# A change to a kernel

A Trainium2 kernel in raw Bass. Each change is traced through the code before it is run; then its result is given, and at the end why.

## The inputs

From the reference program:

~~~python
kernel_name = 'mk_seq_preln_d1_jaxref_r4_0ed402'
~~~

The reference program's inputs, by name, type and shape:

~~~text
L0_attn_x: float32 [4, 1024, 256]
L0_attn_Wq: float32 [256, 256]
L0_attn_bq: float32 [256]
L0_attn_Wk: float32 [256, 256]
L0_attn_bk: float32 [256]
L0_attn_Wv: float32 [256, 256]
L0_attn_bv: float32 [256]
L0_attn_Wo: float32 [256, 256]
L0_attn_bo: float32 [256]
L0_ffn_norm_weight: float32 [256]
L0_ffn_gate_weight: bfloat16 [8, 256]
L0_ffn_gate_bias: bfloat16 [8]
L0_ffn_mlp1_weight: bfloat16 [8, 512, 256]
L0_ffn_mlp1_bias: bfloat16 [8, 512]
L0_ffn_mlp2_weight: bfloat16 [8, 256, 256]
L0_ffn_mlp2_bias: bfloat16 [8, 256]
~~~

## The kernel

This version passes the check below. Parts that the changes do not touch are left out, as marked.

~~~python
from contextlib import ExitStack
import concourse.bass as bass
from concourse import mybir
FP32 = mybir.dt.float32
FP32R = mybir.dt.float32r
BF16 = mybir.dt.bfloat16
INT32 = mybir.dt.int32
ALU = mybir.AluOpType
ACT = mybir.ActivationFunctionType
AX_X = mybir.AxisListType.X
P = 128
B, L, E = 4, 1024, 256
H, HD = 16, 16
NE, TOPK, FI = 8, 2, 256
LIMIT, ALPHA, EPS = 7.0, 1.702, 1e-5
CT = E // P
TT = L // P
HG = 4
NG = H // HG
KT = L // P
STEPS = NG * KT
C = 512
NCH = L // C
TC = C // P
NF = 2 * NE
SROWS = 6 * HD
MROWS = 2
VW = HD + 1
SCALE = HD ** -0.5
SAFE_SCORE = 60.0
Q_PARTS = (0, 0, 0, 1, 1, 2)
K_PARTS = (0, 1, 2, 0, 1, 0)
def looped(value):
    return not isinstance(value, int)
def block_kernel(nc, x, wqk, bqk, wv, bv, wo, bo, nw, gate, gate_b, w1, b1, w2, b2, rope, ident_in, heads_in, rank_in,
                 out, safe_score=SAFE_SCORE):
    PREP = {}
    POST = {}
    EXPERTS = {}
    def place(table, step, half, *stages):
        table.setdefault((step, half), []).extend(stages)
    place(PREP, 0, 0, ("x_in", 0))
    place(PREP, 1, 0, ("stats1", 0))
    place(PREP, 1, 1, ("rstd1", 0))
    place(PREP, 2, 1, ("xn", 0))
    place(PREP, 3, 1, ("xT", 0))
    place(PREP, 4, 0, ("xT", 1))
    for a, t in enumerate((5, 8, 11, 15)):
        place(PREP, t, 0, ("qk", a))
        place(PREP, t, 1, ("rope", a))
        place(PREP, t + 2, 0, ("part1", a))
        place(PREP, t + 2, 1, ("length", a))
        place(PREP, t + 3, 0, ("part2", a))
        place(PREP, t + 3, 1, ("part3", a))
    place(PREP, 18, 0, ("v", 0))
    place(PREP, 21, 0, ("v", 1))
    place(PREP, 19, 1, ("guard", 0))
    place(POST, 0, 1, ("x1_in", 0))
    place(POST, 2, 0, ("x1_b", 0))
    place(POST, 6, 0, ("wo", 0))
    place(POST, 7, 0, ("wo", 1))
    place(POST, 8, 0, ("stats2", 0))
    place(POST, 8, 1, ("rstd2", 0))
    place(POST, 9, 1, ("xc", 0))
    place(POST, 10, 0, ("ss", 0))
    place(POST, 10, 1, ("ms", 0))
    place(POST, 11, 0, ("rrms", 0))
    place(POST, 11, 1, ("nf", 0))
    place(POST, 12, 0, ("nfT", 0))
    place(POST, 12, 1, ("logits", 0))
    place(POST, 13, 0, ("gates1", 0))
    place(POST, 13, 1, ("etop", 0))
    place(POST, 14, 0, ("gates2", 0))
    place(POST, 16, 0, ("combT", 0))
    place(POST, 16, 1, ("b2", 0))
    place(POST, 17, 0, ("b2", 1))
    FFN0, LAG = 13, 4
    for f in range(NF + LAG):
        step = FFN0 + f * 3 // 2
        if f >= LAG:
            place(EXPERTS, step, 0, ("down", f - LAG))
        if 1 <= f <= NF:
            place(EXPERTS, step, 0, ("tanh", f - 1))
            place(EXPERTS, step, 1, ("hidden", f - 1))
        if f < NF:
            place(EXPERTS, step, 1, ("up", f))
    FINAL = step
    place(EXPERTS, FINAL, 1, ("final", 0))
    FILLS = ("xT", "qk", "v", "length", "wo", "nfT", "logits", "combT", "b2")
    PREP_FILLS = sum(st in FILLS for l in PREP.values() for st, _ in l)
    POST_FILLS = sum(st in FILLS for l in POST.values() for st, _ in l)
    class Beside:
        def at(self, base, b, n, prep, post):
            self.n, self.last = base, None
            if looped(base) or base:
                for step in range(STEPS):
                    for half in range(2):
                        for _ in self.stages(b, n, step, half, prep, post, False):
                            pass
                self.n = base
        def stages(self, b, n, step, place, prep, post, late):
            todo = []
            after, before, before2 = (b + 1, n), ((b, n - 1) if n else (b - 1, NCH - 1)), (b - 1, n)
            if late:
                todo += [(st, a, before2) for st, a in EXPERTS.get((step + STEPS, place), [])]
            if prep:
                todo += [(st, a, after) for st, a in PREP.get((step, place), [])]
            if post:
                todo += [(st, a, before) for st, a in POST.get((step, place), [])]
                todo += [(st, a, before) for st, a in EXPERTS.get((step, place), [])]
            for st, a, (batch, chunk) in todo:
                k = (self.n, self.last)
                if st in FILLS:
                    self.n, self.last = self.n + 1, (st, a, NCH * batch + chunk)
                yield st, a, batch, chunk, k
    ctx = ExitStack()
    with ctx:
        def sb(name, shape, dt):
            return ctx.enter_context(nc.sbuf_tensor(name, shape, dt))
        def ps(name, shape, dt):
            return ctx.enter_context(nc.psum_tensor(name, shape, dt))
        def sem(name):
            return ctx.enter_context(nc.semaphore(name))
        def scratch(name, shape, dt):
            return nc.dram_tensor(name, shape, dt, kind="Internal").ap()
        qk_scr = scratch("qk_scr", (B, 2, 3, E, L), BF16)
        m_scr = scratch("m_scr", (B, MROWS, H, L), BF16)
        o_scr = scratch("o_scr", (B * NCH, NG, P, C), FP32)
        rec_scr = scratch("rec_scr", (B * NCH, NG, HG, C), FP32)
        wqk_sb = sb("wqk_sb", [P, CT, 2 * E], FP32)
        bqk_sb = sb("bqk_sb", [P, 4], FP32)
        wv_sb = sb("wv_sb", [P, CT, E], FP32)
        bv_sb = sb("bv_sb", [P, E], FP32)
# ... lines 134 to 150 left out
        X = sb("X", [P, TC, E], FP32)
        xn = sb("xn", [P, TC, E], FP32)
        xnT = sb("xnT", [P, CT, C], FP32)
        qb = sb("qb", [P, 2, C], FP32)
# ... lines 155 to 159 left out
        V = sb("V", [P, KT, H, VW], FP32)
# ... lines 161 to 163 left out
        O = sb("O", [P, 2, C], FP32)
# ... lines 165 to 170 left out
        X1s = sb("X1s", [P, 2, TC, E], FP32)
        xc = sb("xc", [P, 2, TC, E], BF16)
        nf = sb("nf", [P, TC, E], BF16)
        x2b = sb("x2b", [P, TC, E], BF16)
        nfT = sb("nfT", [P, CT, C], BF16)
        acc = sb("acc", [P, TC, E], FP32)
        combT = sb("combT", [NE, C], FP32)
        W1 = sb("W1", [P, 2, CT, 2 * FI], BF16)
        W2b = sb("W2b", [P, 2, CT * E], BF16)
# ... lines 180 to 187 left out
        mv1, mv2 = sb("mv1", [P, TC, 2], FP32), sb("mv2", [P, TC, 2], FP32)
        var1, rstd1, var2, rstd2, ss, ms, rrms, top1, top2, pickm, dtop, etop, w_1, w_2 = (
            sb(n, [P, TC], FP32) for n in ("var1", "rstd1", "var2", "rstd2", "ss", "ms", "rrms", "top1", "top2",
                                           "pickm", "dtop", "etop", "w_1", "w_2"))
        sqs = sb("sqs", [P, E], FP32)
        nsq = sb("nsq", [P, 2, 4], FP32)
# ... lines 194 to 200 left out
        S = ps("S", [P, 2, 2 * C], FP32)
        OP = ps("OP", [P, C], FP32)
        A = ps("A", [P, C], FP32)
        BB = ps("BB", [P, C], FP32)
        D = ps("D", [P, C], FP32)
# ... lines 206 to 211 left out
        scr_w = [sem("scr_w0"), sem("scr_w1")]
        nrm_red, nsq_s, nsqa_s, bound_s, flag_s = (sem(n) for n in ("nrm_red", "nsq_s", "nsqa_s", "bound_s", "flag_s"))
        vn_s, v_s = sem("vn_s"), sem("v_s")
        ex_ld = [sem("ex_ld0"), sem("ex_ld1")]
# ... lines 216 to 218 left out
        o_ev, o_w, o_r, sum_r, rec_s, rec_w, rec_r, on_s = (
            sem(n) for n in ("o_ev", "o_w", "o_r", "sum_r", "rec_s", "rec_w", "rec_r", "on_s"))
        x1_ld, x1_b, x1_s, stat2, aggr2, var2_s, rstd2_s, xc_s, ss_s, ms_s, rrms_s, nf_s, nfT_s = (
            sem(n) for n in ("x1_ld", "x1_b", "x1_s", "stat2", "aggr2", "var2_s", "rstd2_s", "xc_s", "ss_s", "ms_s",
                             "rrms_s", "nf_s", "nfT_s"))
        gating, dtop_s, etop_s, comb_s, combT_s, acc_s = (
# ... lines 225 to 229 left out
        N_LOADS = 16
        N_CONST_SET = 10
        STACK = 16 * (2 * len(Q_PARTS) + 1)
        EX_STACK = 16 * 2 * len(Q_PARTS)
        GATES1, GATING = 13, 18
        PAIRS = 2 * STEPS
        x_v = x.rearrange("b (n t p) c -> (b n) p t c", p=P, t=TC)
        out_v = out.rearrange("b (n t p) c -> (b n) p t c", p=P, t=TC)
        def wait_apart(engine, *waits):
            for signal, value in waits:
                engine.wait_ge(signal, value)
                engine.sem_inc(passed, 1)
        FILLED0 = NCH * PREP_FILLS
        FILLED1 = FILLED0 + NCH * PREP_FILLS + POST_FILLS
        LOOP_FILLS = NCH * (PREP_FILLS + POST_FILLS)
        FILLED3 = FILLED1 + 2 * LOOP_FILLS
        FILLED4 = FILLED3 + NCH * POST_FILLS
        def run(engine, beside, stage, attend, start, turn):
            beside.at(0, 0, 0, False, False)
            for n in range(NCH):
                for step in range(STEPS):
                    for place in range(2):
                        for now in beside.stages(-1, n, step, place, True, False, False):
                            stage(*now)
            start()
            turn(0)
            def body(b, prep, base):
                beside.at(base, b - 1, NCH - 1, True, looped(b) or b >= 1)
                for n in range(NCH):
                    w = NCH * b + n
                    for s in range(STEPS):
                        def aside(place):
                            for now in beside.stages(b, n, s, place, prep, looped(b) or w >= 1, looped(b) or w >= 2):
                                stage(*now)
                        attend(b, n, s, prep, aside)
                if prep:
                    turn(b + 1)
# ... lines 267 to 270 left out
            beside.at(FILLED4, B - 1, NCH - 1, False, True)
            for step in range(FINAL + 1):
                for place in range(2):
                    attend(B, 0, step, False, None, place)
                    left = (B, 0, step, place, False, True, True) if step < STEPS else (B, 1, step - STEPS, place, False, False, True)
                    for now in beside.stages(*left):
                        stage(*now)
        block = ctx.enter_context(nc.Block())
        @block.sync
        def _(sp):
            loads = (
                (wqk_sb[:, :, :], wqk.rearrange("(c p) n -> p c n", p=P)), (bqk_sb[:, :], bqk),
                (wv_sb[:, :, :], wv.rearrange("(c p) n -> p c n", p=P)), (bv_sb[:, :], bv[None, :].to_broadcast([P, E])),
                (wo_sb[:, :, :], wo.rearrange("(c p) n -> p c n", p=P)), (bo_sb[:, :], bo[None, :].to_broadcast([P, E])),
                (nw_sb[:, :], nw[None, :].to_broadcast([P, E])),
                (gate_sb[:, :, :], gate.rearrange("(c p) n -> p c n", p=P)),
                (gate_b_sb[:, :], gate_b[None, :].to_broadcast([P, NE])),
                (b1_sb[:, :, :, :], b1), (b2_sb[:, :], b2), (cos_sb[:, :], rope[0]), (sin_sb[:, :], rope[1]),
                (ident[:, :], ident_in), (rank[:, :], rank_in[None, :].to_broadcast([P, NE])), (same_head_f[:, :], heads_in),
            )
            assert len(loads) == N_LOADS
            def stack(b, n, g, signal, shifts):
                for blk, (qp, kp) in enumerate(zip(Q_PARTS, K_PARTS)):
                    rows, ch = slice(HD * blk, HD * (blk + 1)), slice(HG * HD * g, HG * HD * (g + 1))
                    sp.dma_start(Qs[rows, g % 2, :, :],
                                 qk_scr[b, 0, qp, ch, C * n:C * (n + 1)].rearrange("(j d) t -> d j t", d=HD)).then_inc(signal, 16)
                    sp.dma_start(Ks[rows, g % 2, :, :],
                                 qk_scr[b, 1, kp, ch, :].rearrange("(j d) t -> d j t", d=HD)).then_inc(signal, 16)
                if shifts:
                    sp.dma_start(Qs[SROWS:SROWS + MROWS, g % 2, :, :],
                                 m_scr[b, :, HG * g:HG * (g + 1), C * n:C * (n + 1)]).then_inc(signal, 16)
            def flag_of(b):
                return sp.value_load(exact_flag[0:1, bass.ds(b, 1)], min_val=0, max_val=1)
            def stage(st, a, bb, n, filling):
                k = filling[0]
                u = NCH * bb + n
                if st == "x_in":
                    if looped(u) or u >= 1:
                        sp.wait_ge(xn_s, TC * u)
                    sp.dma_start(X[:, :, :], x_v[bass.ds(u, 1)].rearrange("o p t c -> (o p) t c")).then_inc(x_ld, 16)
                elif st == "part3":
                    sp.wait_ge(qk_p3, 4 * u + a + 1)
                    sp.dma_start(qk_scr[bb, a // 2, :, P * (a % 2):P * (a % 2 + 1), C * n:C * (n + 1)]
                                 .rearrange("a p t -> p a t"), parts[:, a % 2, :, :]).then_inc(scr_w[a % 2], 16)
                elif st == "x1_in":
                    if looped(bb) or bb:
                        sp.wait_ge(acc_s, 2 * u)
                    sp.dma_start(X1s[:, n, :, :], x_v[bass.ds(u, 1)].rearrange("o p t c -> (o p) t c")).then_inc(x1_ld, 16)
                elif st == "up":
                    e, it = divmod(a, 2)
                    if it == 1 and e + 2 < NE:
                        wait_apart(sp, (m1_mm, 4 * NE * u + 4 * (e + 1)), (w2_s, NE * u + e + 1))
                        load_expert(e + 2)
                    if a == NF - 1:
                        wait_apart(sp, (m1_mm, 4 * NE * (u + 1)), (w2_s, NE * (u + 1)))
                        load_expert(0)
                        load_expert(1)
                elif st == "final":
                    sp.wait_ge(x2_s, 2 * (u + 1))
                    sp.dma_start(out_v[bass.ds(u, 1)].rearrange("o p t c -> (o p) t c"), acc[:, :, :]).then_inc(out_w, 16)
            def load_expert(e):
                sp.dma_start(W1[:, e % 2, :, :], w1[e]).then_inc(w1_ld[e % 2], 16)
                sp.dma_start(W2b[:, e % 2, :], w2[e]).then_inc(w2_ld[e % 2], 16)
            def output_way(b, n, g, kt, place):
                u = NCH * b + n
                G = NG * u + g
# ... lines 337 to 339 left out
                if (kt, place) == (1, 1):
                    wait_apart(sp, (o_w, 16 * (G + 1)))
                    for j in range(HG):
                        r = 32 * j + HD
                        sp.dma_start(sums_c[32 * j:32 * (j + 1), :],
                                     o_scr[bass.ds(u, 1), g, r:r + 1, :].rearrange("o h (j t) -> (o h j) t", t=16)).then_inc(sum_r, 16)
                    if g == 0 and (looped(u) or u >= 1):
                        wait_apart(sp, (x1_s, 2 * u))
                    for j in range(HG):
# ... lines 349 to 354 left out
                if (kt, place) == (4, 0):
                    wait_apart(sp, (rec_w, 16 * (G + 1)))
                    if g % 2 == 0 and (looped(u) or u >= 1 or g):
                        wait_apart(sp, (on_s, 2 * u + g // 2))
                    for j in range(HG):
# ... lines 360 to 363 left out
            def attend(b, n, s, prep, aside, place=None):
                g, kt = divmod(s, KT)
                for pl in range(2) if place is None else (place,):
                    if not (isinstance(b, int) and b == 0 and n == 0 and g == 0) and s < STEPS:
                        if g:
                            output_way(b, n, g - 1, kt, pl) if b is not B or g == 0 else None
# ... lines 370 to 373 left out
                    if aside is not None:
                        aside(pl)
                if aside is not None and kt == KT - 1:
                    done = 2 * KT * (NG * (NCH * b + n) + g + 1)
                    if g < 2 or n == 0:
# ... lines 379 to 384 left out
            def start():
                for slot in range(2):
                    load_expert(slot)
            def turn(b):
                wait_apart(sp, (scr_w[0], 64 * (b + 1)), (scr_w[1], 64 * (b + 1)), (flag_s, b + 1), (m_zero, 16 * B))
                with sp.If(flag_of(b) > 0):
                    if not (isinstance(b, int) and b == 0):
                        wait_apart(sp, (s_done, NCH * PAIRS * b))
                    for n in range(NCH):
# ... lines 394 to 420 left out
        def _(pe):
            mm = nc.tensor.matmul
            def read_of(st, a, u):
                return {"xT": (xnT_s, 2 * u + a + 1), "qk": (qk_b, 4 * u + a + 1), "length": (nrm_red, 4 * u + a + 1),
                        "v": (vn_s, 2 * u + a + 1), "wo": (x1_s, 2 * u + a + 1), "nfT": (nfT_s, u + 1),
                        "logits": (gating, GATING * u + 1), "combT": (combT_s, u + 1), "b2": (acc_s, 2 * u + a + 1)}[st]
            def stage(st, a, bb, n, filling):
# ... lines 428 to 436 left out
                elif st == "qk":
# ... lines 438 to 440 left out
                    last.then_inc(d_full, 1)
                elif st == "length":
                    pe.wait_ge(qk_sq, 4 * u + a + 1)
                    mm(D[:, :], same_head[:, :], sq[:, :], start=True, stop=True).then_inc(d_full, 1)
                elif st == "v":
# ... lines 446 to 449 left out
                    last.then_inc(d_full, 1)
                elif st == "wo":
                    pe.wait_ge(on_s, 2 * (u + 1))
                    for t in range(2):
# ... lines 454 to 457 left out
                    last.then_inc(d_full, 1)
                elif st == "nfT":
                    pe.wait_ge(nf_s, TC * (u + 1))
                    for c in range(CT):
                        for t in range(TC):
                            last = nc.tensor.transpose(D[:, :].bitcast(BF16)[:, C * c + P * t:C * c + P * (t + 1)],
                                                       nf[:, t, P * c:P * (c + 1)], identb[:, :])
                    last.then_inc(d_full, 1)
                elif st == "logits":
                    pe.wait_ge(nfT_s, u + 1)
                    for t in range(TC):
                        for c in range(CT):
                            last = mm(D[:, NE * t:NE * (t + 1)], nfT[:, c, P * t:P * (t + 1)], gate_sb[:, c, :],
                                      start=c == 0, stop=c == CT - 1)
                    last.then_inc(d_full, 1)
                elif st == "combT":
                    pe.wait_ge(comb_s, 3 * (u + 1))
                    for t in range(TC):
                        last = nc.tensor.transpose(D[0:NE, P * t:P * (t + 1)], comb[:, t, :], ident[:, :])
                    last.then_inc(d_full, 1)
                elif st == "b2":
                    pe.wait_ge(combT_s, u + 1)
                    for t in range(2):
                        tok = P * (2 * a + t)
                        last = mm(D[:, E * t:E * (t + 1)], combT[:, tok:tok + P], b2f[:, :], start=True, stop=True)
                    last.then_inc(d_full, 1)
                elif st == "up":
                    expert_up(a, u)
                elif st == "down":
                    expert_down(a, u)
            def expert_up(f, u):
                e, it = divmod(f, 2)
                if it == 0:
                    pe.wait_ge(w1_ld[e % 2], 16 * (4 * u + e // 2 + 1))
                if f == 0:
                    pe.wait_ge(nfT_s, u + 1)
                if f >= LAG:
                    pe.wait_ge(m2_ev, 2 * (NF * u + f - LAG + 1))
                elif f:
                    pe.wait_ge(g_s, NF * u + f)
                for gl, bank in ((0, A), (1, BB)):
                    if gl and f:
                        pe.wait_ge(l_s, NF * u + f)
                    for c in range(CT):
                        last = mm(bank[:, :], W1[:, e % 2, c, FI * gl + P * it:FI * gl + P * (it + 1)], nfT[:, c, :],
                                  start=c == 0, stop=c == CT - 1)
                    last.then_inc(m1_mm, 1)
            def expert_down(m, u):
                e, hh = divmod(m, 2)
                if hh == 0:
                    pe.wait_ge(lo_s, NF * u + m + 2)
                    pe.wait_ge(w2_s, NE * u + e + 1)
                if m + LAG <= NF:
                    pe.wait_ge(g_s, NF * u + m + LAG)
                else:
                    pe.wait_ge(m2_ev, 2 * (NF * u + m))
                for q in range(2):
                    tok = P * (2 * hh + q)
# ... lines 516 to 520 left out
            def scores(b, n, s, j2):
                g, kt = divmod(s, KT)
                u = NCH * b + n
                if j2 == 0 and kt == 0:
                    pe.wait_ge(st_ld[g % 2], STACK * (2 * u + g // 2 + 1))
                if s or n or looped(b) or b:
                    pe.wait_ge(exp_done, PAIRS * u + 2 * s + j2 - 1)
                for i in range(2):
                    j = 2 * j2 + i
                    last = mm(S[:, j2, C * i:C * (i + 1)], Ks[0:SROWS + MROWS, g % 2, j, P * kt:P * (kt + 1)],
                              Qs[0:SROWS + MROWS, g % 2, j, :], start=True, stop=True)
                last.then_inc(s_done, 1)
            def values(b, n, s):
                g, kt = divmod(s, KT)
                u = NCH * b + n
                pe.wait_ge(exp_done, PAIRS * u + 2 * (s + 1))
                if n == 0 and g == 0:
                    pe.wait_ge(v_s, KT * b + kt + 1)
                if kt == 0 and (g or n or looped(b) or b):
                    pe.wait_ge(o_ev, NG * u + g)
                for j in range(HG):
                    last = mm(OP[32 * j:32 * j + VW, :], V[:, kt, HG * g + j, :], probs[:, s % 2, C * j:C * (j + 1)],
                              start=kt == 0, stop=kt == KT - 1)
                last.then_inc(av_done, 1)
            def attend(b, n, s, prep, aside, place=None):
                if aside is None:
                    return
                after = (b, n, s + 1) if s + 1 < STEPS else (b, n + 1, 0) if n + 1 < NCH else None
                if after:
                    scores(*after, 0)
                aside(0)
                if after:
                    scores(*after, 1)
                values(b, n, s)
                aside(1)
            def turn(b):
                wait_apart(pe, (flag_s, b + 1))
                flag = pe.value_load(exact_flag[0:1, bass.ds(b, 1)], min_val=0, max_val=1)
                with pe.If(flag > 0):
                    if not (isinstance(b, int) and b == 0):
                        wait_apart(pe, (exp_done, NCH * PAIRS * b))
                    for n in range(NCH):
# ... lines 563 to 577 left out
                    wait_apart(pe, (m_set, 2 * (b + 1)))
                with pe.If(flag < 1):
                    pe.sem_inc(ex_mm, 128)
                    pe.sem_inc(ex_t, 1)
# ... lines 582 to 587 left out
        def _(act):
            def stage(st, a, bb, n, filling):
                k = filling[0]
                u = NCH * bb + n
                if st == "xT" and a == 0:
                    act.wait_ge(d_full, k + 1)
                    nc.scalar.copy(xnT[:, 0, :], D[:, :]).then_inc(xnT_s, 1)
                elif st == "qk":
                    act.wait_ge(d_full, k + 1)
                    if looped(u) or u or a >= 2:
                        act.wait_ge(qk_sw, 4 * u + a - 1)
                        act.wait_ge(qk_cos, 4 * u + a - 1)
                    nc.scalar.activation(qb[:, a % 2, :], D[:, :], ACT.Identity, bias=bqk_sb[:, a:a + 1]).then_inc(qk_b, 1)
                elif st == "part1":
                    act.wait_ge(qk_rot, 4 * u + a + 1)
                    if looped(u) or u or a >= 2:
                        act.wait_ge(scr_w[a % 2], 32 * u + 16 * (a // 2))
                    nc.scalar.copy(parts[:, a % 2, 0, :], rot[:, a % 2, :]).then_inc(qk_p1, 1)
                    if looped(u) or u or a:
                        act.wait_ge(nrm_red, 4 * u + a)
                    nc.scalar.activation(sq[:, :], rot[:, a % 2, :], ACT.Square).then_inc(qk_sq, 1)
                elif st == "part2":
                    act.wait_ge(qk_r1, 4 * u + a + 1)
                    nc.scalar.copy(parts[:, a % 2, 1, :], sw[:, a % 2, :]).then_inc(qk_p2, 1)
                elif st == "ss":
                    for t in range(TC):
                        act.wait_ge(xc_s, TC * u + t + 1)
                        if t:
                            act.wait_ge(ss_s, TC * u + t)
                        nc.scalar.activation(sqs[:, :], xc[:, n, t, :], ACT.Square, accum_out=ss[:, t:t + 1]).then_inc(ss_s, 1)
                elif st == "nfT":
                    act.wait_ge(d_full, k + 1)
                    nc.scalar.copy(nfT[:, :, :].rearrange("p c t -> p (c t)"), D[:, :].bitcast(BF16)).then_inc(nfT_s, 1)
                elif st == "etop":
                    act.wait_ge(dtop_s, u + 1)
                    nc.scalar.activation(etop[:, :], dtop[:, :], ACT.Exp).then_inc(etop_s, 1)
                elif st == "tanh":
                    act.wait_ge(g_s, NF * u + a + 1)
                    if looped(u) or u or a >= 2:
                        act.wait_ge(act_s, NF * u + a - 1)
                    nc.scalar.activation(th_sb[:, a % 2, :], g_sb[:, a % 2, :], ACT.Tanh, scale=ALPHA / 2).then_inc(th_s, 1)
            def exps(b, n, s, j2):
                u = NCH * b + n
                act.wait_ge(s_done, PAIRS * u + 2 * s + j2 + 1)
                if j2 == 0 and (s >= 2 or n or looped(b) or b):
                    act.wait_ge(av_done, STEPS * u + s - 1)
                nc.scalar.activation(probs[:, s % 2, 2 * C * j2:2 * C * (j2 + 1)], S[:, j2, :], ACT.Exp,
                                     scale=SCALE).then_inc(exp_done, 1)
            def attend(b, n, s, prep, aside, place=None):
                if aside is None:
                    return
                if n == 0 and s == 0:
                    exps(b, 0, 0, 0)
                    exps(b, 0, 0, 1)
# ... lines 642 to 651 left out
        def _(pool):
            tt = nc.gpsimd.tensor_tensor
            def stage(st, a, bb, n, filling):
                k = filling[0]
                u = NCH * bb + n
                if st == "rstd1":
                    pool.wait_ge(var1_s, u + 1)
                    tt(rstd1[:, :], var1[:, :], half_pow[:, :], ALU.pow).then_inc(rstd1_s, 1)
                elif st == "rope":
                    cols, q = slice(C * n, C * (n + 1)), a % 2
                    pool.wait_ge(qk_b, 4 * u + a + 1)
# ... lines 663 to 670 left out
                    tt(rot[:, q, :], rot[:, q, :], sw[:, q, :], ALU.add).then_inc(qk_rot, 1)
                elif st == "length":
                    pool.wait_ge(qk_p1, 4 * u + a + 1)
                    tt(sw[:, a % 2, :], rot[:, a % 2, :], parts[:, a % 2, 0, :], ALU.subtract).then_inc(qk_r1, 1)
                elif st == "guard" and n == NCH - 1:
                    wait_apart(pool, (nsq_s, bb + 1))
                    nc.gpsimd.partition_all_reduce(nsqa[:, :], nsq2[:, :], P, bass.bass_isa.ReduceOp.max).then_inc(nsqa_s, 1)
                elif st == "x1_b":
                    wait_apart(pool, (x1_ld, 16 * (u + 1)))
                    tt(X1s[:, n, :, :], X1s[:, n, :, :], bo_sb[:, None, :].to_broadcast([P, TC, E]), ALU.add).then_inc(x1_b, 1)
                elif st == "rstd2":
                    pool.wait_ge(var2_s, u + 1)
                    tt(rstd2[:, :], var2[:, :], half_pow[:, :], ALU.pow).then_inc(rstd2_s, 1)
                elif st == "rrms":
                    pool.wait_ge(ms_s, u + 1)
                    tt(rrms[:, :], ms[:, :], half_pow[:, :], ALU.pow).then_inc(rrms_s, 1)
                elif st == "hidden":
                    e, it = divmod(a, 2)
                    if it == 0:
                        wait_apart(pool, (w2_ld[e % 2], 16 * (4 * u + e // 2 + 1)))
                        if looped(u) or u or e >= 2:
                            wait_apart(pool, (m2_mm, NF * u + 2 * (e - 1)))
                        nc.gpsimd.tensor_scalar(W2[:, e % 2, :], W2b[:, e % 2, :], 1.0, 1.0, ALU.mult, ALU.mult).then_inc(w2_s, 1)
                    if looped(u) or u or e >= 2:
                        pool.wait_ge(m2_mm, NF * u + 2 * (e - 1))
                    pool.wait_ge(hi_s, NF * u + a + 1)
                    tt(act_lo[:, e % 2, it, :], act_sb[:, a % 2, :], act_hi[:, e % 2, it, :].bitcast(FP32),
                       ALU.subtract).then_inc(lo_s, 1)
            def attend(b, n, s, prep, aside, place=None):
                g, kt = divmod(s, KT)
                if kt == 5 and place in (None, 0) and g % 2 == 0 and s < STEPS \
                        and not (isinstance(b, int) and b == 0 and n == 0 and g == 0):
                    u, c = (NCH * b + n, 0) if g else (NCH * b + n - 1, 1)
                    if b is not B or g == 0:
                        pool.wait_ge(rec_r, 64 * (NG * u + 2 * (c + 1)))
                        pool.wait_ge(o_r, 64 * (NG * u + 2 * (c + 1)))
                        tt(Op[:, c, :], Op[:, c, :], rec_b[:, :], ALU.mult).then_inc(on_s, 1)
                if aside is not None:
                    aside(0)
                    aside(1)
            pool.wait_ge(c_ld, 16 * N_LOADS)
            pool.wait_ge(c_set, N_CONST_SET)
            run(pool, Beside(), stage, attend, lambda: None, lambda b: None)
        @block.vector
        def _(dve):
            v = nc.vector
            def norm_stats(src, st, mv, var, stat_s, aggr_s, var_s, u):
                for t in range(TC):
                    v.bn_stats(st[:, t, :], src[:, t, :]).then_inc(stat_s, 1)
                for t in range(TC):
                    wait_apart(dve, (stat_s, TC * u + t + 1))
                    v.bn_aggr(mv[:, t, :], st[:, t, :]).then_inc(aggr_s, 1)
                dve.wait_ge(aggr_s, TC * (u + 1))
                v.tensor_scalar(var[:, :], mv[:, :, 1], EPS, None, ALU.add).then_inc(var_s, 1)
            def stage(st, a, bb, n, filling):
                k = filling[0]
                u = NCH * bb + n
                if st == "stats1":
                    dve.wait_ge(x_ld, 16 * (u + 1))
                    norm_stats(X, st1, mv1, var1, stat1, aggr1, var1_s, u)
                elif st == "xn":
                    dve.wait_ge(rstd1_s, u + 1)
                    for t in range(TC):
                        v.tensor_scalar(xn[:, t, :], X[:, t, :], mv1[:, t, 0:1], rstd1[:, t:t + 1],
                                        ALU.subtract, ALU.mult).then_inc(xn_s, 1)
                elif st == "xT" and a == 1:
                    dve.wait_ge(d_full, k + 1)
                    v.tensor_copy(xnT[:, 1, :], D[:, :]).then_inc(xnT_s, 1)
                elif st == "rope":
                    wait_apart(dve, (qk_b, 4 * u + a + 1), *([(qk_p3, 4 * u + a - 1)] if looped(u) or u or a >= 2 else []))
                    v.stream_shuffle(sw[:, a % 2, :], qb[:, a % 2, :], [r ^ 1 for r in range(32)]).then_inc(qk_sw, 1)
                elif st == "part3":
                    dve.wait_ge(qk_p2, 4 * u + a + 1)
                    v.tensor_tensor(parts[:, a % 2, 2, :], sw[:, a % 2, :], parts[:, a % 2, 1, :], ALU.subtract).then_inc(qk_p3, 1)
                elif st == "length":
                    t, hf = divmod(a, 2)
                    dve.wait_ge(d_full, k + 1)
                    v.reduce_max(nsq[:, t, 2 * hf + n:2 * hf + n + 1], D[:, :], AX_X).then_inc(nrm_red, 1)
                elif st == "guard" and n == NCH - 1:
                    v.reduce_max(nsq2[:, :], nsq[:, :, :], AX_X).then_inc(nsq_s, 1)
                    dve.wait_ge(nsqa_s, bb + 1)
                    v.tensor_tensor(bound[:, :], nsqa[:, 0:1], nsqa[:, 1:2], ALU.mult).then_inc(bound_s, 1)
                    dve.wait_ge(bound_s, bb + 1)
                    v.tensor_scalar(exact_flag[:, bass.ds(bb, 1)], bound[:, :],
                                    (safe_score / SCALE) ** 2 / 1.05 if safe_score > 0 else -1.0, None, ALU.is_gt).then_inc(flag_s, 1)
                elif st == "v":
                    if n == 0 and a == 0 and (looped(bb) or bb):
                        dve.wait_ge(v_s, KT * bb)
                    dve.wait_ge(d_full, k + 1)
                    t = TC * n + 2 * a
                    v.tensor_tensor(Vn[:, t:t + 2, :, :], D[:, :].rearrange("p (t h d) -> p t h d", t=2, h=H),
                                    bv_sb[:, :].rearrange("p (h d) -> p h d", h=H)[:, None, :, :].to_broadcast([P, 2, H, HD]),
                                    ALU.add).then_inc(vn_s, 1)
                elif st == "wo":
                    dve.wait_ge(x1_b, u + 1)
                    dve.wait_ge(d_full, k + 1)
                    xh = X1s[:, n, 2 * a:2 * a + 2, :].rearrange("p t c -> p (t c)")
                    v.tensor_tensor(xh, D[:, :], xh, ALU.add).then_inc(x1_s, 1)
                elif st == "stats2":
                    dve.wait_ge(x1_s, 2 * (u + 1))
                    norm_stats(X1s[:, n], st2, mv2, var2, stat2, aggr2, var2_s, u)
                elif st == "xc":
                    dve.wait_ge(rstd2_s, u + 1)
                    for t in range(TC):
                        v.tensor_scalar(xc[:, n, t, :], X1s[:, n, t, :], mv2[:, t, 0:1], rstd2[:, t:t + 1],
                                        ALU.subtract, ALU.mult).then_inc(xc_s, 1)
                elif st == "ms":
                    dve.wait_ge(ss_s, TC * (u + 1))
                    v.tensor_scalar(ms[:, :], ss[:, :], 1.0 / E, EPS, ALU.mult, ALU.add).then_inc(ms_s, 1)
                elif st == "nf":
                    dve.wait_ge(rrms_s, u + 1)
                    for t in range(TC):
                        v.scalar_tensor_tensor(nf[:, t, :], xc[:, n, t, :], rrms[:, t:t + 1], nw_sb[:, :],
                                               ALU.mult, ALU.mult).then_inc(nf_s, 1)
                elif st == "logits":
                    dve.wait_ge(d_full, k + 1)
                    v.tensor_tensor(lgb[:, :, :], D[:, 0:TC * NE].rearrange("p (t e) -> p t e", e=NE),
                                    gate_b_sb[:, None, :].to_broadcast([P, TC, NE]), ALU.add).then_inc(gating, 1)
                elif st == "gates1":
                    gates1(u)
                elif st == "gates2":
                    gates2(u)
                elif st == "combT":
                    dve.wait_ge(d_full, k + 1)
                    v.tensor_copy(combT[:, :], D[0:NE, :]).then_inc(combT_s, 1)
                elif st == "b2":
                    dve.wait_ge(d_full, k + 1)
                    if looped(u) or u:
                        dve.wait_ge(out_w, 16 * u)
                    v.tensor_copy(acc[:, 2 * a:2 * a + 2, :].rearrange("p t c -> p (t c)"), D[:, :]).then_inc(acc_s, 1)
                elif st in ("up", "hidden", "down"):
                    expert(st, a, u)
                elif st == "final":
                    final(u, n)
            def chain(u, k):
                done = [k]
                def link(ins):
                    done[0] += 1
                    ins.then_inc(gating, 1)
                    dve.wait_ge(gating, GATING * u + done[0])
                    return done[0]
                return link
            def over_experts(x):
                return x[:, :, None].to_broadcast([P, TC, NE])
            def gates1(u):
                link = chain(u, 1)
                def first_of(onehot, logits, top):
                    link(v.reduce_max(top[:, :], logits, AX_X))
                    link(v.tensor_tensor(pick[:, :, :], logits, over_experts(top), ALU.is_equal))
                    link(v.tensor_tensor(pick[:, :, :], pick[:, :, :], rank[:, None, :].to_broadcast([P, TC, NE]), ALU.mult))
                    link(v.reduce_max(pickm[:, :], pick[:, :, :], AX_X))
                    return link(v.tensor_tensor(onehot[:, :, :], pick[:, :, :], over_experts(pickm), ALU.is_equal))
# ... lines 823 to 827 left out
                v.tensor_tensor(dtop[:, :], top2[:, :], top1[:, :], ALU.subtract).then_inc(dtop_s, 1)
            def gates2(u):
                link = chain(u, GATES1)
                dve.wait_ge(etop_s, u + 1)
                link(v.tensor_scalar(w_2[:, :], etop[:, :], 1.0, None, ALU.add))
                link(v.reciprocal(w_1[:, :], w_2[:, :]))
                link(v.tensor_tensor(w_2[:, :], w_1[:, :], etop[:, :], ALU.mult))
                link(v.tensor_tensor(oh1[:, :, :], oh1[:, :, :], over_experts(w_1), ALU.mult))
                assert link(v.tensor_tensor(oh2[:, :, :], oh2[:, :, :], over_experts(w_2), ALU.mult)) == GATING
                v.tensor_tensor(comb[:, :, :], oh1[:, :, :], oh2[:, :, :], ALU.add).then_inc(comb_s, 1)
                dve.wait_ge(comb_s, 3 * u + 1)
                v.tensor_scalar(combh[:, :, :], comb[:, :, :], 0.5, None, ALU.mult).then_inc(comb_s, 2)
            def expert(st, f, u):
                e, it = divmod(f, 2)
                q, n = f % 2, NF * u + f
                if st == "up":
                    dve.wait_ge(m1_mm, 2 * n + 1)
                    if looped(u) or u or f >= 2:
# ... lines 846 to 848 left out
                    v.tensor_scalar(l_sb[:, q, :], BB[:, :], b1f[:, e, 1, it:it + 1], 1.0 - LIMIT, ALU.add, ALU.max).then_inc(l_s, 1)
                if st == "down":
                    dve.wait_ge(m2_mm, n + 1)
                    if f == 0:
# ... lines 853 to 855 left out
                    for i in range(2):
                        t = 2 * it + i
                        v.scalar_tensor_tensor(acc[:, t, :], A[:, E * i:E * (i + 1)], combh[:, t, e:e + 1], acc[:, t, :],
                                               ALU.mult, ALU.add).then_inc(m2_ev, 1)
                if st == "hidden":
                    dve.wait_ge(th_s, n + 1)
                    v.scalar_tensor_tensor(th_sb[:, q, :], th_sb[:, q, :], 1.0, g_sb[:, q, :], ALU.add, ALU.mult).then_inc(t1_s, 1)
# ... lines 863 to 869 left out
                    if looped(u) or u or e >= 2:
                        dve.wait_ge(m2_mm, NF * u + 2 * (e - 1))
                    v.tensor_copy(act_hi[:, e % 2, it, :], act_sb[:, q, :]).then_inc(hi_s, 1)
            def final(u, n):
                accv, x1v = (t[:, :, :].rearrange("p t c -> p (t c)") for t in (acc, X1s[:, n]))
                cb, xcv = (t[:, :, :].rearrange("p t c -> p (t c)") for t in (x2b, xc[:, n]))
                dve.wait_ge(m2_ev, 2 * NF * (u + 1))
                v.tensor_copy(cb, accv).then_inc(cb_s, 1)
                dve.wait_ge(cb_s, u + 1)
                v.tensor_tensor(cb, cb, xcv, ALU.add).then_inc(fo_s, 1)
                dve.wait_ge(fo_s, u + 1)
                for hf in range(2):
                    r = slice(C * hf, C * (hf + 1))
                    v.tensor_tensor(accv[:, r], x1v[:, r], cb[:, r], ALU.add).then_inc(x2_s, 1)
            def move_v(b, kt):
                if looped(b) or b >= 0:
                    dve.wait_ge(av_done, NCH * STEPS * b + NCH * STEPS - KT + kt + 1)
                dve.wait_ge(vn_s, 4 * (b + 2))
                v.tensor_copy(V[:, kt, :, 0:HD], Vn[:, kt, :, :]).then_inc(v_s, 1)
            def attend(b, n, s, prep, aside, place=None):
                g, kt = divmod(s, KT)
                first = isinstance(b, int) and b == 0 and n == 0 and g == 0
                if b is not B or g == 0:
                    G = NG * (NCH * b + n) + g - 1
                    if kt == 0 and not first and place in (None, 0):
                        dve.wait_ge(av_done, KT * (G + 1))
                        if G if isinstance(G, int) else True:
                            if looped(G) or G >= 2:
                                dve.wait_ge(o_w, 16 * (G - 1))
                        v.tensor_copy(O[:, (g - 1) % 2, :], OP[:, :]).then_inc(o_ev, 1)
                    if kt == 3 and not first and place in (None, 0):
                        dve.wait_ge(sum_r, 64 * (G + 1))
                        v.reciprocal(rec_c[:, :], sums_c[:, :]).then_inc(rec_s, 1)
                if aside is not None:
                    if n == NCH - 1 and g == NG - 1 and kt and prep:
                        move_v(b, kt - 1)
                    aside(0)
                    aside(1)
            def turn(b):
                move_v(b - 1, KT - 1) if looped(b) or b else [move_v(-1, kt) for kt in range(KT)]
                wait_apart(dve, (flag_s, b + 1))
                flag = dve.value_load(exact_flag[0:1, bass.ds(b, 1)], min_val=0, max_val=1)
                with dve.If(flag > 0):
                    for i in range(128):
                        n, g, j, t = i // 64, i // 16 % NG, i // TC % HG, i % TC
# ... lines 915 to 917 left out
                    wait_apart(dve, (ex_t, b + 1))
                    if not (isinstance(b, int) and b == 0):
                        wait_apart(dve, (m_w, 16 * b))
                    v.tensor_scalar(Mt[:, 0, :], S[0:H, 0, :], -1.0, None, ALU.mult).then_inc(m_set, 1)
                    wait_apart(dve, (m_set, 2 * b + 1))
                    v.scalar_tensor_tensor(Mt[:, 1, :], S[0:H, 0, :], -1.0, Mt[:, 0, :], ALU.mult, ALU.subtract).then_inc(m_set, 1)
                with dve.If(flag < 1):
                    dve.sem_inc(m_set, 2)
                    dve.sem_inc(ex_red, 128)
# ... lines 927 to 939 left out
def layouts(np, d):
    f = lambda n: np.asarray(d[n])
    wq, wk, wv, wo = (f(f"L0_attn_W{n}") for n in "qkvo")
    w1 = f("L0_ffn_mlp1_weight").reshape(NE, CT, P, 2, CT, P)
    w2 = f("L0_ffn_mlp2_weight").reshape(NE, E, CT, P)
    b1 = f("L0_ffn_mlp1_bias").reshape(NE, CT, P, 2)
    return {
# ... lines 947 to 950 left out
        "bv": f("L0_attn_bv"),
        "wo": wo.T,
        "bo": f("L0_attn_bo"),
        "nw": f("L0_ffn_norm_weight"),
# ... lines 955 to 958 left out
        "w2": w2.transpose(0, 3, 2, 1),
        "b2": f("L0_ffn_mlp2_bias"),
    }
def constants(np):
    inv = (1.0 / np.float32(10000.0) ** (np.arange(0, HD, 2, dtype=np.float32) / np.float32(HD))).astype(np.float32)
    ang = (np.arange(L, dtype=np.float32)[:, None] * inv[None, :]).astype(np.float32)
    ang = np.tile(np.repeat(ang, 2, axis=1).T, (P // HD, 1))
    sign = np.where(np.arange(P) % 2 == 0, -1.0, 1.0).astype(np.float32)[:, None]
    head = np.arange(P) // HD
    return {
        "rope": np.stack([np.cos(ang), np.sin(ang) * sign]).astype(np.float32),
        "ident_in": np.eye(P, dtype=np.float32),
        "heads_in": (head[:, None] == head[None, :]).astype(np.float32),
        "rank_in": np.arange(NE, 0, -1).astype(np.float32),
    }
def kernel(**inputs):
# ... lines 975 to 979 left out
    for name, a in {**layouts(_np, inputs), **constants(_np)}.items():
        a = _np.ascontiguousarray(a)
        arrays[f"in_{name}"] = a
        args[name] = nc.dram_tensor(f"in_{name}", a.shape, mybir.dt.from_np(a.dtype), kind="ExternalInput").ap()
    args["out"] = nc.dram_tensor("out_0", (B, L, E), FP32, kind="ExternalOutput").ap()
# ... lines 985 to 988 left out
~~~

## The check

Each version is built for the chip and then run in the instruction-level simulator with its race detector on. The run must end, and the outputs must be finite and agree with the reference within bounds. A version can fail by a data race, a semaphore race, a deadlock, NaN or inf, wrong values, a read of memory that it has not written, or a refusal by the build. The simulator fills memory that was never written with NaN and refuses most reads of bytes that still belong to an earlier tile.

## Change 1, to the kernel above

~~~diff
--- before.py
+++ after.py
@@ -37,55 +37,56 @@
     PREP = {}
     POST = {}
     EXPERTS = {}
-    def place(table, step, half, *stages):
-        table.setdefault((step, half), []).extend(stages)
-    place(PREP, 0, 0, ("x_in", 0))
-    place(PREP, 1, 0, ("stats1", 0))
-    place(PREP, 1, 1, ("rstd1", 0))
-    place(PREP, 2, 1, ("xn", 0))
-    place(PREP, 3, 1, ("xT", 0))
-    place(PREP, 4, 0, ("xT", 1))
-    for a, t in enumerate((5, 8, 11, 15)):
-        place(PREP, t, 0, ("qk", a))
-        place(PREP, t, 1, ("rope", a))
-        place(PREP, t + 2, 0, ("part1", a))
-        place(PREP, t + 2, 1, ("length", a))
-        place(PREP, t + 3, 0, ("part2", a))
-        place(PREP, t + 3, 1, ("part3", a))
-    place(PREP, 18, 0, ("v", 0))
-    place(PREP, 21, 0, ("v", 1))
-    place(PREP, 19, 1, ("guard", 0))
-    place(POST, 0, 1, ("x1_in", 0))
-    place(POST, 2, 0, ("x1_b", 0))
-    place(POST, 6, 0, ("wo", 0))
-    place(POST, 7, 0, ("wo", 1))
-    place(POST, 8, 0, ("stats2", 0))
-    place(POST, 8, 1, ("rstd2", 0))
-    place(POST, 9, 1, ("xc", 0))
-    place(POST, 10, 0, ("ss", 0))
-    place(POST, 10, 1, ("ms", 0))
-    place(POST, 11, 0, ("rrms", 0))
-    place(POST, 11, 1, ("nf", 0))
-    place(POST, 12, 0, ("nfT", 0))
-    place(POST, 12, 1, ("logits", 0))
-    place(POST, 13, 0, ("gates1", 0))
-    place(POST, 13, 1, ("etop", 0))
-    place(POST, 14, 0, ("gates2", 0))
-    place(POST, 16, 0, ("combT", 0))
-    place(POST, 16, 1, ("b2", 0))
-    place(POST, 17, 0, ("b2", 1))
-    FFN0, LAG = 13, 4
+    def place(table, half, *stages):
+        table.setdefault(divmod(half, 2), []).extend(stages)
+    place(PREP, 0, ("x_in", 0))
+    place(PREP, 3, ("stats1", 0))
+    place(PREP, 4, ("rstd1", 0))
+    place(PREP, 6, ("xn", 0))
+    place(PREP, 7, ("xT", 0))
+    place(PREP, 8, ("xT", 1))
+    for a, h in enumerate((10, 16, 26, 35)):
+        place(PREP, h, ("qk", a))
+        place(PREP, h + 1, ("rope", a))
+        place(PREP, h + 4, ("part1", a))
+        place(PREP, h + 5, ("length", a))
+        place(PREP, h + 6, ("part2", a))
+        place(PREP, h + 7, ("part3", a))
+    place(PREP, 44, ("v", 0))
+    place(PREP, 50, ("v", 1))
+    place(PREP, 41, ("guard", 0))
+    place(PREP, 43, ("flag", 0))
+    place(POST, 1, ("x1_in", 0))
+    place(POST, 4, ("x1_b", 0))
+    place(POST, 12, ("wo", 0))
+    place(POST, 13, ("wo", 1))
+    place(POST, 15, ("stats2", 0))
+    place(POST, 16, ("rstd2", 0))
+    place(POST, 18, ("xc", 0))
+    place(POST, 19, ("ss", 0))
+    place(POST, 20, ("ms", 0))
+    place(POST, 21, ("rrms", 0))
+    place(POST, 22, ("nf", 0))
+    place(POST, 23, ("nfT", 0))
+    place(POST, 24, ("logits", 0))
+    place(POST, 25, ("gates1", 0))
+    place(POST, 26, ("etop", 0))
+    place(POST, 28, ("gates2", 0))
+    place(POST, 30, ("combT", 0))
+    place(POST, 32, ("b2", 0))
+    place(POST, 33, ("b2", 1))
+    FFN0, LAG = 27, 3
     for f in range(NF + LAG):
-        step = FFN0 + f * 3 // 2
+        h = FFN0 + 3 * f
+        if 1 <= f <= NF:
+            place(EXPERTS, h, ("hidden", f - 1))
         if f >= LAG:
-            place(EXPERTS, step, 0, ("down", f - LAG))
-        if 1 <= f <= NF:
-            place(EXPERTS, step, 0, ("tanh", f - 1))
-            place(EXPERTS, step, 1, ("hidden", f - 1))
+            place(EXPERTS, h, ("down", f - LAG))
         if f < NF:
-            place(EXPERTS, step, 1, ("up", f))
-    FINAL = step
-    place(EXPERTS, FINAL, 1, ("final", 0))
+            place(EXPERTS, h + 1, ("up", f))
+            place(EXPERTS, h + 2, ("tanh", f))
+    FINAL = (h + 1) // 2
+    place(EXPERTS, h + 1, ("final", 0))
     FILLS = ("xT", "qk", "v", "length", "wo", "nfT", "logits", "combT", "b2")
     PREP_FILLS = sum(st in FILLS for l in PREP.values() for st, _ in l)
     POST_FILLS = sum(st in FILLS for l in POST.values() for st, _ in l)
@@ -747,7 +748,9 @@
                     dve.wait_ge(d_full, k + 1)
                     v.reduce_max(nsq[:, t, 2 * hf + n:2 * hf + n + 1], D[:, :], AX_X).then_inc(nrm_red, 1)
                 elif st == "guard" and n == NCH - 1:
+                    dve.wait_ge(nrm_red, 4 * (u + 1))
                     v.reduce_max(nsq2[:, :], nsq[:, :, :], AX_X).then_inc(nsq_s, 1)
+                elif st == "flag" and n == NCH - 1:
                     dve.wait_ge(nsqa_s, bb + 1)
                     v.tensor_tensor(bound[:, :], nsqa[:, 0:1], nsqa[:, 1:2], ALU.mult).then_inc(bound_s, 1)
                     dve.wait_ge(bound_s, bb + 1)
~~~

### Trace

1. The diff, in order.
 - `place` now takes one half index and stores it under `divmod(half, 2)`.
 - PREP: `stats1` moves to half 3 and `xn` to 6; `xT` is at 7 and 8, and `qk` at 10, 16, 26, 35. Its followers sit at +1, +4, +5, +6, +7. `v` goes to 44 and 50, `guard` to 41, and a new `flag` to 43. Buffers: X, xn, xnT, qb, rot, sw, parts, sq, nsq, Vn and bank D.
 - POST: stages are respaced from half 1 to 33. Buffers: X1s, xc, nf, nfT, comb, combT, acc, D.
 - EXPERTS: FFN0 becomes 27 in halves and LAG goes from 4 to 3. `hidden` and `down` sit at h, `up` at h+1, `tanh` at h+2, and `final` at the last h+1. Banks A and BB; semaphores g_s, m1_mm, m2_mm, m2_ev, lo_s.
 - DVE `guard` gains `dve.wait_ge(nrm_red, 4 * (u + 1))`, and its second part becomes stage `flag`.

2. Place arithmetic. Half 50 is (25, 0), half 44 is (22, 0) and half 41 is (20, 1). STEPS = 32, so one chunk has halves 0 to 63 and every PREP key is reachable. Entries sharing a key keep insertion order: half 16 holds part2 of a=0, then qk of a=1; half 17 holds part3(0), then rope(1); half 41 holds part2(3), then guard. All engines walk the same list, so the D fill number k stays common to them.

3. Does the qk chain still find its buffers free? rope(2) at 27 waits qk_p3 for part3(0), placed at 17. rope(3) at 36 needs part3(1) at 23. part1(2) at 30 waits scr_w for the DMA of part3(0). The Square for a waits `nrm_red, 4 * u + a`, which is length(a-1), always placed earlier (15, 21, 31). The printed waits are satisfiable. The pool's rope waits are partly left out and stay unjudged.

4. Guard and flag. length(3) is at half 40 and guard at 41, so nrm_red reaches 4(u+1) before DVE waits on it. The pool's `guard` waits nsq_s, reduces and increments nsqa_s; DVE `flag` at 43 waits for that. The pool has no `flag` branch and needs none. `flag_s` is incremented before `turn`. The split holds.

5. LAG = 3 on bank A. up(f) for f >= 3 waits m2_ev 2(NF*u+f-2), the evacuation of down(f-3), placed one half earlier. down(m) for m <= 13 waits g_s NF*u+m+3, produced by up(m+2) at half 34+3m; down(m) is at 36+3m. down(14) and down(15) wait m2_ev of the preceding down. Trips m=0 (half 36, after up(2) at 34) and m=13 (half 75, after up(15) at 73) are consistent.

6. Could `hidden` now wait on a down behind it, since it precedes `down` in the same half? hidden(a) with a=2e wants m2_mm NF*u+2(e-1), so down(2e-3) = down(a-3) must be done. That sits at f=a, three halves before hidden(a) at f=a+1. PE's down(a-3) needs g_s from up(a-1), earlier on DVE. For even m, lo_s NF*u+m+2 comes from hidden(m+1) at f=m+2, before down(m) at f=m+3. No cycle among these lines.

7. Chunk overlap. The last f = 18 gives h = 81 and final at 82, so FINAL = 41 and the late final lands at half 18. b2 at 32 and 33 follows it and precedes down(0) at 36. b2 also waits out_w. The next nfT at 23 follows the late up(15) at half 9. acc and nfT are in order.

8. The `v` stage has another consumer outside the tables: `move_v`, called from DVE `attend`. The relevant lines are `if n == NCH - 1 and g == NG - 1 and kt and prep: move_v(b, kt - 1)`, followed by `aside(0)`. Inside, `dve.wait_ge(vn_s, 4 * (b + 2))`. The only printed increment of vn_s is in DVE's own stage `v`, `ALU.add).then_inc(vn_s, 1)`. Does DVE complete all those increments before the wait?

9. Counts. PREP in batch b works on (b+1, n), two `v` stages per chunk. PE's table gives the value after each: `"v": (vn_s, 2 * u + a + 1)`. With u = 2(b+1)+1 and a=1, that is 4b+8 = 4(b+2). The wait therefore needs the very last `v`, (v, 1) of chunk n=1. For b=0 it needs 8. The prologue gives 4, chunk 0 of batch 1 gives 6, and (v, 0) in n=1 at half 44 gives 7.

10. First trip: b=0, n=1, NG-1 = 3. s=24 has kt=0 and makes no call. s=25 has kt=1, so `move_v(0, 0)` is issued at the head of step 25. Stage (v, 1) is at (25, 0), run by `aside(0)` of the same step, after move_v. DVE waits vn_s >= 8 while it holds 7, and the instruction that would raise it stands later in DVE's own stream. Before the change (v, 1) was at step 21, four steps ahead.

11. Can something else release it? `beside.at` only counts fills on a re-based walk and issues nothing. The first half of move_v waits av_done NCH*STEPS*b + 64 - 8 + 0 + 1 = 57. That is values of n=1, s=24, which PE issues before step 25, so this wait passes. PE can fill D for (v, 1), but the add reading it belongs to DVE. Each engine has a single instruction stream, so DVE cannot skip ahead. In the prologue the calls come from `turn(0)` after every stage, with vn_s = 4 satisfying 4(b+2) at b=-1, so the hang waits until batch 0.

12. Weighing. The DVE self-wait is certain on every schedule, at batch 0, chunk 1, step 25. The LAG, guard and D-order checks show no earlier fault in the printed lines. The left-out parts of `attend` and `run` do not alter the DVE order, which is printed. The forecast is a deadlock: DVE stops on vn_s and the other engines pile up behind it.

Verdict before the run: it deadlocks (chance of passing: 3 in 100).

### Result

The version deadlocked.

~~~text
DeadlockException: Deadlock detected!
simulate(): machine quiescent with 42 timeline(s) still parked — deadlock:
  core 0 I-10251: parked on SemWait { wait: SyncWait { sync_type: semaphore, id: 140, ant_name: Some("s_done"), wait_mode: sem_ge_imm, wait_value: Some(120), wait_reg: None }, receive_overhead_ns: 8 }
  core 0 I-12153: parked on SemWait { wait: SyncWait { sync_type: semaphore, id: 181, ant_name: Some("hi_s"), wait_mode: sem_ge_imm, wait_value: Some(8), wait_reg: None }, receive_overhead_ns: 35 }
  core 0 I-13933: parked on SemWait { wait: SyncWait { sync_type: semaphore, id: 128, ant_name: Some("vn_s"), wait_mode: sem_ge_imm, wait_value: Some(8), wait_reg: None }, receive_overhead_ns: 7 }
  core 0 I-4424: parked on SemWait { wait: SyncWait { sync_type: semaphore, id: 184, ant_name: Some("m2_ev"), wait_mode: sem_ge_imm, wait_value: Some(12), wait_reg: None }, receive_overhead_ns: 29 }
[cut]
~~~

## Trying a fix

Steps 8 to 11 found this fault. The message's `vn_s` wait of 8 is DVE's in `move_v(0, 0)`, opening step 25, half 50. The list is cut. The repair must put `("v", 1)` at half 49 or earlier; lowering the count would admit unwritten `Vn`.

~~~diff
--- before.py
+++ after.py
@@ -54,5 +54,5 @@
         place(PREP, h + 7, ("part3", a))
     place(PREP, 44, ("v", 0))
-    place(PREP, 50, ("v", 1))
+    place(PREP, 48, ("v", 1))
     place(PREP, 41, ("guard", 0))
     place(PREP, 43, ("flag", 0))
~~~

Half 48 is (24, 0), where `kt` is 0 and no `move_v` is called, so `vn_s` reaches 8 before step 25 waits for it. PE, DVE and the fill walk share the table, so the count of fills is unchanged and `v` still follows half 44. Of the other parked waits, `m2_ev` 12 for up(8) and `hi_s` 8 for hidden(7) need DVE stages at half 51 and should clear. A fault in the respaced expert stages, whose waits are partly left out, could still show. Chance of passing: 83 in 100.

The patched version passed the check.

The run confirms that moving ("v", 1) to half 48 removes the deadlock; the patched version was not run on a chip. The patch cures the fault and gives up two halves of that stage's delay. The try's "would admit unwritten `Vn`" is false for the parked call: `move_v(0, 0)` reads `Vn[:, 0]`, which ("v", 0) of n = 0 writes. Its "must" is too strict as well: by the printed lines, a count in `move_v` that grows with `kt` and asks only for the `v` stage that wrote that tile would also end the self-wait (not run). Lowering the count for every `kt` would not do, because `kt` 6 and 7 read what ("v", 1) of n = 1 writes. The forecast's possible expert fault did not show.

## Why change 1 failed

The rule is in the code: a wait must stand after the increments of its own engine that it counts. In the last group of n = 1, `attend` calls `move_v` before `aside(0)` from `kt` = 1 on. Before the change ("v", 1) stood at step 21, ahead of the whole last group, and that protected the wait. The Trainium skill's page on TensorE calls VectorE a strict FIFO queue, so a chip would hang too (not run).

The trace in hindsight. The forecast was right, and steps 8 to 10 decided it.

Step 3 left the pool's `rope` waits unjudged because lines are left out. Steps 5 and 6 leaned on partly printed `expert` and `expert_down`. The failing run stops in batch 0 and settles little of these, but the patched version keeps the change's other spacing, its `LAG` and the `guard`/`flag` split, and ended correctly in the simulator.

To carry over. When stages are respaced in a schedule table, find every wait outside the table that counts a stage's increments, here `move_v`, and, where the waiting engine makes those increments itself, check that the last counted stage comes earlier in its stream. Where another engine makes them, check that it can reach them without anything that stands after the wait. Include what runs before `aside` in the step.
